# A change to a kernel

A Trainium2 kernel in Tile for eight cores. Each change is traced through the code before it is run; then its result is given, and at the end why.

## The inputs

From the reference program:

~~~python
kernel_name = 'mk_adj_preln_d4_adj_r2_cc2d4e'
~~~

The reference program's inputs, by name, type and shape, before any split over the cores:

~~~text
x: bfloat16 [8, 1024, 128]
adj: bfloat16 [8, 1024, 1024]
L0_gnn_eps: bfloat16 [1]
L0_gnn_W1: bfloat16 [128, 256]
L0_gnn_b1: bfloat16 [256]
L0_gnn_W2: bfloat16 [256, 128]
L0_gnn_b2: bfloat16 [128]
L1_gnn_W: bfloat16 [128, 128]
L1_gnn_b: bfloat16 [128]
L2_gnn_W_q: bfloat16 [128, 128]
L2_gnn_W_k: bfloat16 [128, 128]
L2_gnn_W_v: bfloat16 [128, 128]
L2_gnn_W_e: bfloat16 [8, 1]
L2_gnn_W_o: bfloat16 [128, 128]
L3_gnn_W: bfloat16 [4, 128, 128]
L3_gnn_w1: bfloat16 [4, 128]
L3_gnn_b1: bfloat16 [4]
L3_gnn_w2: bfloat16 [4, 128]
L3_gnn_b2: bfloat16 [4]
L3_gnn_alpha: bfloat16 [4]
L3_gnn_bias: bfloat16 [4, 128]
~~~

## The kernel

This version passes the check below. Lines that stand in the diff are not repeated here, as marked.

~~~python
import concourse.bass as bass
import concourse.tile as tile
from concourse import mybir
from concourse.masks import make_identity
from concourse.kernels.custom_comms.mesh import tile_mesh_allgather_device
F32 = mybir.dt.float32
BF = mybir.dt.bfloat16
ALU = mybir.AluOpType
ACT = mybir.ActivationFunctionType
AX = mybir.AxisListType
P = 128
NT = 8
N = 1024
D = 128
HW = 512
def input_shard_spec():
    core = ("core_a", "core_b", "hbm")
    return {"x": (core, None, None), "adj": (core, None, None)}
def kernel(tc, ins, outs):
    nc = tc.nc
    out = outs[0]
    from contextlib import ExitStack
    with ExitStack() as st:
        cp = st.enter_context(tc.tile_pool(name="const", bufs=1))
        wk = st.enter_context(tc.tile_pool(name="work", bufs=2))
        sm = st.enter_context(tc.tile_pool(name="small", bufs=4))
        ps = st.enter_context(tc.tile_pool(name="psum", bufs=1, space=bass.MemoryType.PSUM))
        ET_ = mybir.EngineType
        yb, every = body(tc, nc, ins, out, cp, wk, sm, ps, lambda: tc.manual_schedule(engines={ET_.PE, ET_.Activation, ET_.DVE}))
        gather(tc, nc, out, yb, every)
def body(tc, nc, ins, out, cp, wk, sm, ps, manual):
    V, S, G, T = nc.vector, nc.scalar, nc.gpsimd, nc.tensor
    def big(dt=F32, shape=None):
        return ps.tile(shape or [P, 1024], dt, name="S", tag="S", bufs=3)
    def small(dt=F32, shape=None, tag=None):
        return ps.tile(shape or [P, 512], dt, name="A", tag="A", bufs=2)
    idb = cp.tile([P, P], BF, name="idb")
    make_identity(nc, idb[:])
    ones = cp.tile([P, P], BF, name="ones")
    G.memset(ones[:], 1.0)
    epsc = cp.tile([P, 1], F32, name="epsc")
    V.memset(epsc[:], 1e-5)
    wrm = cp.tile([P, HW], BF, name="wrm")
    V.memset(wrm[:], 0.001)
    S.preload_act_table_set("natural_log_exp_and_others")
    xb = cp.tile([P, NT, D], BF, name="xb", tag="xb")
    xin = ins["x"][0].rearrange("(a p b) d -> p a b d", a=2, p=P, b=4)
    adj = ins["adj"][0].rearrange("(a p b) m -> a b p m", a=2, p=P, b=4)
    adjN = cp.tile([P, NT, N], BF, name="adjN", tag="adjN")
    W1 = cp.tile([P, 256], BF, name="W1")
    W2 = cp.tile([P, 2, D], BF, name="W2")
    L1W = cp.tile([P, D], BF, name="L1W")
    Wqkvo = cp.tile([P, 4, D], BF, name="Wqkvo")
    W3 = cp.tile([P, 4, D], BF, name="W3")
    sv = cp.tile([P, 23], BF, name="sv")
    b2 = cp.tile([P, D], BF, name="b2")
    l1b = cp.tile([P, D], BF, name="l1b")
    biasb = cp.tile([P, 512], BF, name="biasb")
    w12 = cp.tile([P, 2, 4], BF, name="w12")
    def ld(o, i):
        nc.sync.dma_start(out=o, in_=i)
    def lda(t):
        ld(adjN[:, t, :], adj[t // 4, t % 4])
    ld(xb[:].rearrange("p (a b) d -> p a b d", a=2), xin)
    lda(0)
    ld(sv[:, 0:1], ins["L0_gnn_eps"][:].partition_broadcast(P))
    lda(1)
    ld(sv[:, 1:3], ins["L0_gnn_b1"].rearrange("(k p) -> p k", p=P))
    lda(2)
    ld(b2[:], ins["L0_gnn_b2"][:].partition_broadcast(P))
    lda(3)
    ld(W1[:], ins["L0_gnn_W1"][:, :])
    lda(4)
    ld(W2[:], ins["L0_gnn_W2"].rearrange("(k p) d -> p k d", p=P))
    lda(5)
    lda(6)
    lda(7)
    ld(L1W[:], ins["L1_gnn_W"][:, :])
    for i, nm in enumerate(("q", "k", "v", "o")):
        ld(Wqkvo[:, i, :], ins["L2_gnn_W_" + nm][:, :])
    ld(l1b[:], ins["L1_gnn_b"][:].partition_broadcast(P))
    ld(sv[:, 3:11], ins["L2_gnn_W_e"].rearrange("h o -> (h o)").partition_broadcast(P))
    ld(sv[:, 11:15], ins["L3_gnn_alpha"][:].partition_broadcast(P))
    ld(sv[:, 15:19], ins["L3_gnn_b1"][:].partition_broadcast(P))
    ld(sv[:, 19:23], ins["L3_gnn_b2"][:].partition_broadcast(P))
    ld(W3[:], ins["L3_gnn_W"].rearrange("h f o -> f h o"))
    ld(w12[:, 0, :], ins["L3_gnn_w1"].rearrange("h o -> o h"))
# ... lines 88 to 103 stand in the diff
        rs = sm.tile([P, NT], F32, name="rs")
        S.activation(rs[:, :nt], lnv[:, :nt], ACT.Exp, scale=-0.5)
        return rs
    def ln_nm(mv, rs, t0, nt, extra=None):
        if extra is not None:
            V.tensor_tensor(rs[:, :nt], rs[:, :nt], extra[:, t0:t0 + nt], op=ALU.mult)
        nm = sm.tile([P, NT], F32, name="nm")
        V.scalar_tensor_tensor(nm[:, :nt], mv[:, :nt, 0], -1.0, rs[:, :nt], op0=ALU.mult, op1=ALU.mult)
        return nm
    def ln_apply(dst, src, t0, nt, rs, nm, nact=2):
        ys = []
        for k in range(nt):
            t = t0 + k
            if k < nact:
                S.activation(dst[:, t, 0:D], src[:, t, :], ACT.Relu, bias=nm[:, k:k + 1], scale=rs[:, k:k + 1])
            else:
                y = sm.tile([P, D], F32, name="lny")
                V.tensor_scalar(y[:], src[:, t, :], rs[:, k:k + 1], nm[:, k:k + 1], op0=ALU.mult, op1=ALU.add)
                ys.append((t, y))
        for t, y in ys:
            V.tensor_scalar(dst[:, t, 0:D], y[:], 0.0, None, op0=ALU.max)
    h0 = cp.tile([P, NT, D], BF, name="h0", tag="hA")
    adjT = cp.tile([P, NT, N], BF, name="adjT")
    svf = cp.tile([P, 23], F32, name="svf")
    eps1, we, al = svf[:, 0:1], svf[:, 3:11], svf[:, 11:15]
    b1 = svf[:, 1:3]
    epsI = cp.tile([P, P], BF, name="epsI")
    weI = cp.tile([P, 8, P], BF, name="weI")
    wT = cp.tile([P, 5, D], BF, name="wT")
    o1 = cp.tile([P, 2, N], BF, name="o1", tag="zp")
    h1 = cp.tile([P, NT, D], BF, name="h1")
    h0T = cp.tile([P, N], BF, name="h0T", tag="h0T")
    deg = cp.tile([P, NT], F32, name="deg")
    dpos = cp.tile([P, NT], F32, name="dpos")
    dinv = cp.tile([P, NT], F32, name="dinv")
    amax = cp.tile([P, NT], BF, name="amax")
    G.tensor_copy(out=svf[:, 0:3], in_=sv[:, 0:3])
    G.tensor_tensor(xs[:], xb[:], b2[:].unsqueeze(1).to_broadcast([P, NT, D]), op=ALU.add)
    def colblk(a, t, b):
        return a[:, t, :].rearrange("p (a q b) -> p a b q", a=2, q=P, b=4)[:, b // 4, b % 4, :]
    def Tst(t):
        pt = small(BF, [P, NT, P])
        for b in range(NT):
            T.transpose(pt[:, b, :], colblk(adjN, t, b), idb[:])
        return pt
    def Tev(t, pt):
        if t % 2 == 0:
            S.copy(out=adjT[:, :, t * P:(t + 1) * P], in_=pt[:])
        else:
            V.tensor_copy(out=adjT[:, :, t * P:(t + 1) * P], in_=pt[:])
    pag = big()
    pdb = big(F32, [P, 2, 512])
    pcc = big(F32, [P, NT, D])
    def Ast(c):
        c0 = c * 256
        pa = pag[:, c0:c0 + 256]
        for m in range(NT):
            T.matmul(pa, lhsT=h0[:, m, :], rhs=adjT[:, m, c0:c0 + 256], start=(m == 0), stop=(m == NT - 1))
            if m < 2:
                T.matmul(pag[:, c0 + m * P:c0 + (m + 1) * P], lhsT=h0[:, 2 * c + m, :], rhs=epsI[:], start=False, stop=False, skip_group_check=True)
    def Aev(c):
        c0 = c * 256
        S.copy(out=h0T[:, c0:c0 + 256], in_=pag[:, c0:c0 + 256])
    def Dmm(c):
        for t in (2 * c, 2 * c + 1):
            for m in range(NT):
                T.matmul(pdb[:, 0, t:t + 1], lhsT=adjT[:, m, t * P:(t + 1) * P], rhs=ones[:, 0:1], start=(m == 0), stop=(m == NT - 1))
    def Dst():
        V.tensor_scalar(deg[:], pdb[:, 0, 0:NT], 1.0, None, op0=ALU.add)
        V.tensor_scalar(dpos[:], deg[:], 0.0, None, op0=ALU.is_gt)
        V.tensor_scalar(dinv[:], deg[:], 1e-18, None, op0=ALU.max)
        S.activation(dinv[:], dinv[:], ACT.Ln)
        S.activation(dinv[:], dinv[:], ACT.Exp, scale=-0.5)
    def Dfin():
        V.tensor_tensor(dinv[:], dinv[:], dpos[:], op=ALU.mult)
    def Bst(c):
        c0 = c * 256
        pa = pdb[:, 1, :].rearrange("p (k n) -> p k n", k=2)
        for k in range(2):
            T.matmul(pa[:, k, :], lhsT=W1[:, k * P:(k + 1) * P], rhs=h0T[:, c0:c0 + 256], start=True, stop=True)
        S.activation(o1[:, 0, c0:c0 + 256], pa[:, 0, :], ACT.Relu, bias=b1[:, 0:1])
        V.tensor_scalar(o1[:, 1, c0:c0 + 256], pa[:, 1, :], b1[:, 1:2], 0.0, op0=ALU.add, op1=ALU.max)
    def Cst(c):
        cs = slice(2 * c, 2 * c + 2)
        for t in (2 * c, 2 * c + 1):
            for k in range(2):
                T.matmul(pcc[:, t, :], lhsT=o1[:, k, t * P:(t + 1) * P], rhs=W2[:, k, :], start=(k == 0), stop=(k == 1))
        V.tensor_tensor(xs[:, cs, :], xs[:, cs, :], pcc[:, cs, :], op=ALU.add)
    def Mx(t):
        m1 = wk.tile([P, 512], BF, name="m1")
        V.tensor_tensor(m1[:], adjN[:, t, 0:512], adjN[:, t, 512:1024], op=ALU.max)
        m2 = wk.tile([P, 256], BF, name="m2")
        V.tensor_tensor(m2[:], m1[:, 0:256], m1[:, 256:512], op=ALU.max)
        V.reduce_max(amax[:, t:t + 1], m2[:], axis=AX.X)
    qkw = cp.tile([P, 2, 2, 4, 32], BF, name="qkw")
    G.memset(qkw[:], 0.0)
    wTr = wT[:].rearrange("p w (g h d) -> p w g h d", g=2, h=4)
    a1T = cp.tile([P, N], BF, name="a1T", tag="aggT")
    h2 = cp.tile([P, NT, D], BF, name="h2", tag="hA")
    h2T = cp.tile([P, N], BF, name="h2T")
    qk = cp.tile([P, 2, 2, N], BF, name="qk", tag="qk")
    vx = cp.tile([P, NT, 8, 17], BF, name="vx")
    maskT = cp.tile([P, NT, N], BF, name="maskT")
    def mask(j):
        V.tensor_scalar(maskT[:, j, :], adjT[:, j, :], 0.0, None, op0=ALU.not_equal)
    def warm(n, ps_):
        for _ in range(n):
            T.matmul(ps_, lhsT=wrm[:, 0:P], rhs=wrm[:], start=True, stop=True)
    def early():
        warm(8, pdb[:, 1, :])
        p0 = Tst(0)
        p1 = Tst(1)
        m0 = ln_bn(xb, 0, 4)
        s0 = ln_rs(m0, 4)
        m1 = ln_bn(xb, 4, 4)
        n0 = ln_nm(m0, s0, 0, 4)
        ln_apply(h0, xb, 0, 4, s0, n0)
        s1 = ln_rs(m1, 4)
        warm(2, pdb[:, 1, :])
        Tev(0, p0)
        n1 = ln_nm(m1, s1, 4, 4)
        Tev(1, p1)
        ln_apply(h0, xb, 4, 4, s1, n1)
        p2 = Tst(2)
        p3 = Tst(3)
        V.scalar_tensor_tensor(epsI[:], idb[:], eps1, idb[:], op0=ALU.mult, op1=ALU.add)
        Tev(2, p2)
        Tev(3, p3)
        Ast(0)
        p4 = Tst(4)
        Aev(0)
        p5 = Tst(5)
        Tev(4, p4)
        Tev(5, p5)
        Bst(0)
        Ast(1)
        p6 = Tst(6)
        Aev(1)
        Cst(0)
        p7 = Tst(7)
# ... lines 244 to 277 stand in the diff
                T.matmul(pa1[:, nh * HW:(nh + 1) * HW], lhsT=h1[:, m, :], rhs=adjT[:, m, nh * HW:(nh + 1) * HW], start=(m == 0), stop=(m == NT - 1))
            if m < 7:
                T.matmul(pa1[:, m * P:(m + 1) * P], lhsT=h1[:, m, :], rhs=idb[:], start=False, stop=False, skip_group_check=True)
            if m == 6:
# ... lines 282 to 287 stand in the diff
            agg1(m)
        V.tensor_scalar(qkw[:, 0, :, :, 0:16], wTr[:, 0], 0.25, None, op0=ALU.mult)
        V.tensor_copy(out=qkw[:, 1, :, :, 0:16], in_=wTr[:, 1])
        for j in range(5):
            mask(j)
        Mx(0)
        V.tensor_copy(out=a1T[:, 0:HW], in_=pa1[:, 0:HW])
        S.copy(out=a1T[:, HW:N], in_=pa1[:, HW:N])
        pl1 = big(F32, [P, NT, D])
        def W1st(hf):
            for t in range(hf * 4, hf * 4 + 4):
                T.matmul(pl1[:, t, :], lhsT=a1T[:, t * P:(t + 1) * P], rhs=wT[:, 4, :], start=True, stop=True)
        def l1t(hf, a, b, tmp=None):
            t0 = hf * 4
            if tmp is None:
                tmp = wk.tile([P, 4, D], F32, name="l1tmp", bufs=1)
            for t in range(t0 + a, t0 + b):
                V.scalar_tensor_tensor(tmp[:, t - t0, :], pl1[:, t, :], dinv[:, t:t + 1], l1b[:], op0=ALU.mult, op1=ALU.add)
            return tmp
        def l1x(hf, tmp):
# ... lines 308 to 315 stand in the diff
        warm(12, pdb[:, 1, :])
        t1_ = l1t(1, 0, 2)
        nA = ln_nm(mA, sA, 0, 4)
        ln_apply(h2, xs, 0, 4, sA, nA, 2)
        l1t(1, 2, 4, t1_)
        transpose_rows(h2T, h2, 0, 4)
        l1x(1, t1_)
        mB = ln_bn(xs, 4, 4)
        qkst(0, 0)
        sB = ln_rs(mB, 4)
        vst(0)
        nB = ln_nm(mB, sB, 4, 4)
        ln_apply(h2, xs, 4, 4, sB, nB, 2)
    G.tensor_copy(out=svf[:, 3:23], in_=sv[:, 3:23])
    for h in range(8):
        G.tensor_scalar(weI[:, h, :], idb[:], we[:, h:h + 1], None, op0=ALU.mult)
    G.memset(vx[:, :, :, 16:17], 1.0)
    def transpose_rows(dst, src, t0, nt, act=False):
        pt = small(BF, [P, NT, P])
        for t in range(t0, t0 + nt):
            T.transpose(pt[:, t - t0, :], src[:, t, 0:D], idb[:])
        (S.copy if act else V.tensor_copy)(out=dst[:, t0 * P:(t0 + nt) * P], in_=pt[:, :nt, :].rearrange("p a b -> p (a b)"))
    def qkst(hf, g):
        sl = slice(hf * HW, (hf + 1) * HW)
        pa = big(F32, [P, 2, 512])
        for w in range(2):
            T.matmul(pa[:, w, :], lhsT=qkw[:, w, g].rearrange("p h d -> p (h d)"), rhs=h2T[:, sl], start=True, stop=True)
        if g == 0:
            V.tensor_copy(out=qk[:, g, 0, sl], in_=pa[:, 0])
            S.copy(out=qk[:, g, 1, sl], in_=pa[:, 1])
        else:
            S.copy(out=qk[:, g, :, sl], in_=pa[:])
    def vst(hf):
        pa = small(F32, [P, 4, 8, 16])
        for q in range(4):
            t = hf * 4 + q
            T.matmul(pa[:, q].rearrange("p h d -> p (h d)"), lhsT=h2T[:, t * P:(t + 1) * P], rhs=wT[:, 2, :], start=True, stop=True)
        V.tensor_copy(out=vx[:, hf * 4:hf * 4 + 4, :, 0:16], in_=pa[:])
    amd = cp.tile([P, NT, P], BF, name="amd", tag="zm")
    amB = cp.tile([P, N], BF, name="amB", tag="h0T")
    dfT = cp.tile([P, NT, N], BF, name="dfT", tag="adjN")
    MT = cp.tile([P, NT, N], BF, name="MT")
    ET = cp.tile([P, NT, N], BF, name="ET")
    W3T = cp.tile([P, 4, D], BF, name="W3T")
    ww1 = cp.tile([P, 4, P], BF, name="ww1")
    ww1f = cp.tile([P, 4], F32, name="ww1f")
    ww2 = cp.tile([P, 4], BF, name="ww2")
    w3s = cp.tile([P, 4, D], BF, name="w3s")
    w3a = cp.tile([P, 4, D], BF, name="w3a")
    oma = cp.tile([P, 4], F32, name="oma")
    i4 = cp.tile([P, 4, P], BF, name="i4")
    G.tensor_copy(out=i4[:], in_=idb[:].unsqueeze(1).to_broadcast([P, 4, P]))
    row0 = cp.tile([P, P], BF, name="row0")
    G.memset(row0[:], 0.0)
    G.memset(row0[0:1, :], 1.0)
    qI = cp.tile([P, P], BF, name="qI")
    bsum = cp.tile([P, 4], F32, name="bsum")
    h3 = cp.tile([P, NT, D + 1], BF, name="h3")
    G.memset(h3[:, :, D:D + 1], 1.0)
    h3T = cp.tile([P, N], BF, name="h3T")
    fts = cp.tile([P, NT, 4, D + 1], BF, name="fts")
    rB = cp.tile([P, 4, N], BF, name="rB")
    tj = cp.tile([P, NT, 4], F32, name="tj")
    vj = cp.tile([P, NT, 4], F32, name="vj")
    def w3prep1():
        pw = small(BF, [P, NT, P])
        for h in range(4):
            T.transpose(pw[:, h, :], W3[:, h, :], idb[:])
        V.tensor_copy(out=W3T[:], in_=pw[:, 0:4, :])
    def w3prep2():
        pf = small(F32, [P, 2, 4])
        for w in range(2):
            for h in range(4):
                T.matmul(pf[:, w, h:h + 1], lhsT=W3T[:, h, :], rhs=w12[:, w, h:h + 1], start=True, stop=True)
        V.tensor_copy(out=ww1f[:], in_=pf[:, 0, :])
        V.tensor_copy(out=ww2[:], in_=pf[:, 1, :])
        G.tensor_copy(out=ww1[:], in_=ww1f[:].unsqueeze(2).to_broadcast([P, 4, P]))
    def w3prep3():
        V.tensor_scalar(oma[:], al, -1.0, 1.0, op0=ALU.mult, op1=ALU.add)
        for h in range(4):
            V.tensor_scalar(w3s[:, h, :], W3[:, h, :], oma[:, h:h + 1], None, op0=ALU.mult)
    def w3prep4():
        for h in range(4):
            V.tensor_scalar(w3a[:, h, :], W3[:, h, :], al[:, h:h + 1], None, op0=ALU.mult)
        V.tensor_scalar(qI[:], idb[:], 0.25, None, op0=ALU.mult)
        V.tensor_tensor(bsum[:], svf[:, 15:19], svf[:, 19:23], op=ALU.add)
    def amx1():
        G.tensor_copy(out=amd[:], in_=amax[:].unsqueeze(2).to_broadcast([P, NT, P]))
    def amx2(hf):
        pm = small()
        for t in range(4):
            T.matmul(pm[:, t * P:(t + 1) * P], lhsT=amd[:, hf * 4 + t, :], rhs=idb[:], start=True, stop=True)
        V.tensor_copy(out=amB[:, hf * HW:(hf + 1) * HW], in_=pm[:])
    def dft(j):
        G.tensor_tensor(dfT[:, j, :], adjT[:, j, :], amB[:], op=ALU.subtract)
    def mtq(j):
        S.activation(MT[:, j, 0:HW], dfT[:, j, 0:HW], ACT.Exp, scale=1e9)
    fill = {}
    def at(step, f):
        fill.setdefault(step, []).append(f)
    at(0, lambda: transpose_rows(h2T, h2, 4, 4, act=True))
    at(1, lambda: qkst(1, 0))
    at(1, lambda: vst(1))
    at(1, lambda: mask(5))
    at(2, lambda: (mask(6), mask(7)))
    at(3, lambda: qkst(0, 1))
    at(5, lambda: qkst(1, 1))
    for i, st_ in enumerate((4, 6, 7, 9, 10, 12, 13)):
        at(st_, lambda t=1 + i: Mx(t))
    at(5, w3prep1)
    at(8, w3prep2)
    at(8, w3prep3)
    at(11, w3prep4)
    at(14, amx1)
    at(16, lambda: amx2(0))
    at(17, lambda: (amx2(1), [dft(j) for j in range(NT)]))
    for j in range(4):
        at(24 + j, lambda j=j: mtq(j))
    for i in range(5):
        at(27 + i, lambda i=i: prework(i // 2, i % 2, True))
# ... lines 436 to 496 stand in the diff
        epi = None
        cur = {}
        def flush_av():
            ih, g, j, ws = pends.pop(0)
# ... lines 501 to 518 stand in the diff
            for g in range(2):
                for j in range(NT):
                    prs = [big(F32, [P, 2, 512]) for _ in range(2)]
                    for hh in range(4):
                        T.matmul(prs[hh // 2][:, hh % 2, :], lhsT=weI[:, g * 4 + hh, :], rhs=adjT[:, j, isl], start=True, stop=False)
# ... lines 524 to 534 stand in the diff
                        S.activation(e[:], prs[pr][:], ACT.Exp)
                        w = wk.tile([P, 2, 512], BF, name="w", tag="w", bufs=6)
# ... lines 537 to 565 stand in the diff
        off = [0, 129, 512, 641]
        for j in range(NT):
# ... lines 568 to 658 stand in the diff
def gather(tc, nc, out, yb, every):
    qs = [nc.scalar, nc.sync]
    tile_mesh_allgather_device(tc, every[:], yb[:].rearrange("p t d -> p (t d)"), "R P F -> S P R F", replica_groups=[list(range(8))])
    ov = out.rearrange("r (a p b) d -> r p a (b d)", a=2, p=P, b=4)
    for r in range(8):
        qs[r % 2].dma_start(out=ov[r], in_=every[:, r, :].rearrange("p (a f) -> p a f", a=2))
~~~

## The check

Each version is built for the chip and then run in the instruction-level simulator with its race detector on. The run must end, and the outputs must be finite and agree with the reference within bounds. A version can fail by a data race, a semaphore race, a deadlock, NaN or inf, wrong values, a read of memory that it has not written, or a refusal by the build. The simulator fills memory that was never written with NaN and refuses most reads of bytes that still belong to an earlier tile. Tile gives a tile its slot at its first write; tiles of one tag take their slots in the order in which the code first writes them, while other ready work may be reordered; a deadlock over slots is found when the kernel is built.

## Change 1, to the kernel above

~~~diff
--- before.py
+++ after.py
@@ -88,16 +88,20 @@
     ld(w12[:, 1, :], ins["L3_gnn_w2"].rearrange("h o -> o h"))
     ld(biasb[:], ins["L3_gnn_bias"].rearrange("h o -> (h o)").partition_broadcast(P))
     xs = cp.tile([P, NT, D], F32, name="xs")
-    def ln_bn(src, t0, nt):
-        mv = sm.tile([P, NT, 2], F32, name="mv")
+    def ln_bn1(src, t0, nt):
         bss = []
         for t in range(t0, t0 + nt):
-            bs = sm.tile([P, 6], F32, name="bs", bufs=5)
+            bs = sm.tile([P, 6], F32, name="bs", bufs=9)
             V.bn_stats(out=bs[:], in_=src[:, t, :])
             bss.append(bs)
-        for k in range(nt):
+        return bss
+    def ln_ag(bss):
+        mv = sm.tile([P, NT, 2], F32, name="mv")
+        for k in range(len(bss)):
             V.bn_aggr(out=mv[:, k, :], in_=bss[k][:])
         return mv
+    def ln_bn(src, t0, nt):
+        return ln_ag(ln_bn1(src, t0, nt))
     def ln_rs(mv, nt):
         lnv = sm.tile([P, NT], F32, name="lnv")
         S.activation(lnv[:, :nt], mv[:, :nt, 1], ACT.Ln, bias=epsc[:])
@@ -244,34 +248,37 @@
         Tev(6, p6)
         Tev(7, p7)
         Bst(1)
+        bA = ln_bn1(xs, 0, 2)
         Ast(2)
-        Dmm(0)
         Aev(2)
         Cst(1)
+        Dmm(0)
+        Bst(2)
+        bA += ln_bn1(xs, 2, 2)
+        Ast(3)
+        Aev(3)
         Dmm(1)
-        Bst(2)
-        Ast(3)
+        Cst(2)
+        Bst(3)
         Dmm(2)
-        mA = ln_bn(xs, 0, 4)
-        Aev(3)
         Dmm(3)
-        Cst(2)
+        bB = ln_bn1(xs, 4, 2)
         Dst()
-        Bst(3)
+        mA = ln_ag(bA)
         sA = ln_rs(mA, 4)
-        warm(4, pdb[:, 1, :])
+        Dfin()
+        Cst(3)
+        nA = ln_nm(mA, sA, 0, 4, dinv)
         pw = small(BF, [P, NT, P])
         T.transpose(pw[:, 4, :], L1W[:], idb[:])
         for i in range(4):
             T.transpose(pw[:, i, :], Wqkvo[:, i, :], idb[:])
-        Dfin()
-        Cst(3)
-        warm(6, pdb[:, 1, :])
-        nA = ln_nm(mA, sA, 0, 4, dinv)
+        warm(3, pdb[:, 1, :])
         ln_apply(h1, xs, 0, 4, sA, nA, 3)
-        mB = ln_bn(xs, 4, 4)
+        bB += ln_bn1(xs, 6, 2)
+        mB = ln_ag(bB)
+        sB = ln_rs(mB, 4)
         S.copy(out=wT[:], in_=pw[:, 0:5, :])
-        sB = ln_rs(mB, 4)
         pa1 = big()
         def agg1(m):
             for nh in range(2):
@@ -282,6 +289,7 @@
                 T.matmul(pa1[:, 7 * P:8 * P], lhsT=h1[:, 7, :], rhs=idb[:], start=False, stop=False, skip_group_check=True)
         for m in range(4):
             agg1(m)
+        warm(4, pdb[:, 1, :])
         nB = ln_nm(mB, sB, 4, 4, dinv)
         ln_apply(h1, xs, 4, 4, sB, nB)
         for m in range(4, NT):
@@ -308,8 +316,8 @@
             hs = slice(hf * 4, hf * 4 + 4)
             V.scalar_tensor_tensor(xs[:, hs, :], tmp[:], 0.0, xs[:, hs, :], op0=ALU.max, op1=ALU.add)
         W1st(0)
+        t0_ = l1t(0, 0, 4)
         W1st(1)
-        t0_ = l1t(0, 0, 4)
         l1x(0, t0_)
         mA = ln_bn(xs, 0, 4)
         sA = ln_rs(mA, 4)
@@ -436,61 +444,99 @@
     def epilogue(ih, att):
         t0 = ih * 4
         last = ih == 1
-        pt = small(BF, [P, 4, P])
+        ts = slice(t0, t0 + 4)
+        cs = slice(t0 * P, (t0 + 4) * P)
+        pt = small(BF, [P, NT, P])
         for q in range(4):
             T.transpose(pt[:, q, :], att[:, q, :], idb[:])
-        aT = wk.tile([P, 4, P], BF, name="aT")
-        V.tensor_copy(out=aT[:], in_=pt[:])
+        yield
+        aT = wk.tile([P, 4, P], BF, name="aT", bufs=1)
+        V.tensor_copy(out=aT[:], in_=pt[:, 0:4, :])
         yield
         po = small(F32, [P, 4, D])
         for q in range(4):
             T.matmul(po[:, q, :], lhsT=aT[:, q, :], rhs=wT[:, 3, :], start=True, stop=True)
-        V.tensor_tensor(xs[:, t0:t0 + 4, :], xs[:, t0:t0 + 4, :], po[:], op=ALU.add)
+        yield
+        V.tensor_tensor(xs[:, ts, :], xs[:, ts, :], po[:], op=ALU.add)
+        yield
         yield
         mv = ln_bn(xs, t0, 4)
         yield
+        yield
         rs = ln_rs(mv, 4)
+        yield
+        yield
         nm = ln_nm(mv, rs, t0, 4)
         ln_apply(h3, xs, t0, 4, rs, nm, 2 if last else 0)
-        yield
-        transpose_rows(h3T, h3, t0, 4)
-        G.tensor_scalar(xs[:, t0:t0 + 4, :], xs[:, t0:t0 + 4, :], -1.0, None, op0=ALU.add)
+        G.tensor_scalar(xs[:, ts, :], xs[:, ts, :], -1.0, None, op0=ALU.add)
+        yield
+        pt = small(BF, [P, NT, P])
+        for q in range(4):
+            T.transpose(pt[:, q, :], h3[:, t0 + q, 0:D], idb[:])
+        yield
+        V.tensor_copy(out=h3T[:, cs], in_=pt[:, 0:4, :].rearrange("p a b -> p (a b)"))
         yield
         pf2 = small(F32, [P, 4, 4])
         for q in range(4):
-            t = t0 + q
-            T.matmul(pf2[:, q, :], lhsT=h3T[:, t * P:(t + 1) * P], rhs=ww2[:], start=True, stop=True)
-        S.activation(vj[:, t0:t0 + 4, :], pf2[:], ACT.Exp, scale=0.2)
+            T.matmul(pf2[:, q, :], lhsT=h3T[:, (t0 + q) * P:(t0 + q + 1) * P], rhs=ww2[:], start=True, stop=True)
+        if last:
+            prb = [big(F32, [P, 2, 512]) for _ in range(2)]
+            for h in range(4):
+                T.matmul(prb[h // 2][:, h % 2, :], lhsT=ww1[:, h, :], rhs=h3T[:, cs], start=True, stop=True)
+        yield
+        S.activation(vj[:, ts, :], pf2[:], ACT.Exp, scale=0.2)
         f2b = sm.tile([P, 4, 4], F32, name="f2b")
         V.tensor_tensor(f2b[:], pf2[:], bsum[:].unsqueeze(1).to_broadcast([P, 4, 4]), op=ALU.add)
-        S.activation(tj[:, t0:t0 + 4, :], f2b[:], ACT.Exp, scale=0.8)
-        V.tensor_copy(out=fts[:, t0:t0 + 4, :, D:D + 1], in_=vj[:, t0:t0 + 4, :].unsqueeze(3))
-        yield
+        S.activation(tj[:, ts, :], f2b[:], ACT.Exp, scale=0.8)
+        V.tensor_copy(out=fts[:, ts, :, D:D + 1], in_=vj[:, ts, :].unsqueeze(3))
+        yield
+        if last:
+            pfb = [big(F32, [P, 2, 512])]
         for h in range(4):
-            pp = small(F32, [P, 512])
-            T.matmul(pp[:], lhsT=ww1[:, h, :], rhs=h3T[:, t0 * P:(t0 + 4) * P], start=True, stop=True)
-            S.activation(rB[:, h, t0 * P:(t0 + 4) * P], pp[:], ACT.Exp, scale=0.8)
-            if h % 2:
+            if not last:
+                pp = small(F32, [P, 512])
+                T.matmul(pp[:], lhsT=ww1[:, h, :], rhs=h3T[:, cs], start=True, stop=True)
                 yield
-        for t in range(t0, t0 + 4):
-            pp = small(F32, [P, 4, D])
-            pf_ = pp[:].rearrange("p h d -> p (h d)")
-            T.matmul(pf_, lhsT=h3T[:, t * P:(t + 1) * P], rhs=w3a[:].rearrange("p h d -> p (h d)"), start=True, stop=False)
-            T.matmul(pf_, lhsT=row0[:], rhs=biasb[:], start=False, stop=True)
-            V.tensor_tensor(fts[:, t, :, 0:D], pp[:], vj[:, t, :].unsqueeze(2).to_broadcast([P, 4, D]), op=ALU.mult)
-            if t % 2:
+                S.activation(rB[:, h, cs], pp[:], ACT.Exp, scale=0.8)
                 yield
-    def unit_dve(ih, h, jp, name, tag, bufs, pool=False):
+        for q in range(4):
+            t = t0 + q
+            if last:
+                if q == 2:
+                    yield
+                    S.activation(rB[:, 0:2, cs], prb[0][:], ACT.Exp, scale=0.8)
+                    S.activation(rB[:, 2:4, cs], prb[1][:], ACT.Exp, scale=0.8)
+                    yield
+                    pfb.append(big(F32, [P, 2, 512]))
+                pp = pfb[q // 2][:, q % 2, :]
+            else:
+                pt_ = small(F32, [P, 512])
+                pp = pt_[:]
+            T.matmul(pp, lhsT=h3T[:, t * P:(t + 1) * P], rhs=w3a[:].rearrange("p h d -> p (h d)"), start=True, stop=False)
+            T.matmul(pp, lhsT=row0[:], rhs=biasb[:], start=False, stop=True)
+            if not last:
+                yield
+                V.tensor_tensor(fts[:, t, :, 0:D], pp.rearrange("p (h d) -> p h d", h=4), vj[:, t, :].unsqueeze(2).to_broadcast([P, 4, D]), op=ALU.mult)
+                yield
+        if last:
+            yield
+            for q in range(4):
+                V.tensor_tensor(fts[:, t0 + q, :, 0:D], pfb[q // 2][:, q % 2, :].rearrange("p (h d) -> p h d", h=4), vj[:, t0 + q, :].unsqueeze(2).to_broadcast([P, 4, D]), op=ALU.mult)
+            yield
+    def unit_u(ih, h, jp):
         isl = slice(ih * HW, (ih + 1) * HW)
         u = wk.tile([P, 2, 512], BF, name="u", tag="e", bufs=4)
         for k in range(2):
             V.tensor_scalar(u[:, k, :], rB[:, h, isl], tj[:, jp * 2 + k, h:h + 1], 1.0, op0=ALU.mult, op1=ALU.max)
+        return u
+    def unit_w(ih, jp, u, name, tag, bufs, pool=False):
+        isl = slice(ih * HW, (ih + 1) * HW)
         w = wk.tile([P, 2, 512], BF, name=name, tag=tag, bufs=bufs)
         (G if pool else V).tensor_tensor(w[:], u[:], MT[:, jp * 2:jp * 2 + 2, isl], op=ALU.mult)
         return w
     pre = {}
     def prework(h, jp, pool=False):
-        pre[h, jp] = unit_dve(0, h, jp, "wa", "wa", 8, pool)
+        pre[h, jp] = unit_w(0, jp, unit_u(0, h, jp), "wa", "wa", 8, pool)
     with manual():
         early()
         pends = []
@@ -501,18 +547,16 @@
             if j == 0:
                 cur["pA"] = small(F32, [P, 4, 4, 17])
                 if g == 0:
-                    cur["att"] = wk.tile([P, 4, D], BF, name="att")
+                    cur["att"] = wk.tile([P, 4, D], BF, name="att", bufs=1)
             pA, att = cur["pA"], cur["att"]
             for hh in range(4):
                 for it in range(4):
                     T.matmul(pA[:, it, hh, :], lhsT=ws[hh // 2][:, hh % 2, it * P:(it + 1) * P], rhs=vx[:, j, g * 4 + hh, :], start=(j == 0 and hh == 0 and it == 0), stop=(j == NT - 1), skip_group_check=True)
-            if j == NT - 1:
-                rc = sm.tile([P, 4, 4, 1], F32, name="rc")
-                V.reciprocal(rc[:], pA[:, :, :, 16:17])
-                V.tensor_tensor(att[:, :, g * 64:(g + 1) * 64].rearrange("p a (h d) -> p a h d", h=4), pA[:, :, :, 0:16], rc[:].to_broadcast([P, 4, 4, 16]), op=ALU.mult)
-                if g == 1:
-                    return epilogue(ih, att)
-            return None
+            return (ih, g, pA, att) if j == NT - 1 else None
+        def normalise(ih, g, pA, att):
+            rc = sm.tile([P, 4, 4, 1], F32, name="rc")
+            V.reciprocal(rc[:], pA[:, :, :, 16:17])
+            V.tensor_tensor(att[:, :, g * 64:(g + 1) * 64].rearrange("p a (h d) -> p a h d", h=4), pA[:, :, :, 0:16], rc[:].to_broadcast([P, 4, 4, 16]), op=ALU.mult)
         step = 0
         for ih in range(2):
             isl = slice(ih * HW, (ih + 1) * HW)
@@ -524,11 +568,9 @@
                     for hh in range(4):
                         r = 32 * hh
                         T.matmul(prs[hh // 2][:, hh % 2, :], lhsT=qk[r:r + 32, g, 1, j * P:(j + 1) * P], rhs=qk[r:r + 32, g, 0, isl], start=False, stop=True, tile_position=(r, 0))
-                    ne = None
-                    if len(pends) == 2:
-                        ne = flush_av()
-                        if ne is not None:
-                            epi = ne
+                    done = flush_av() if len(pends) == 2 else None
+                    if epi is not None:
+                        next(epi, None)
                     ws = []
                     for pr in range(2):
                         e = wk.tile([P, 2, 512], BF, name="e", tag="e", bufs=4)
@@ -537,29 +579,57 @@
                         V.tensor_tensor(w[:], e[:], maskT[:, j, isl].unsqueeze(1).to_broadcast([P, 2, 512]), op=ALU.mult)
                         ws.append(w)
                     pends.append((ih, g, j, ws))
-                    if epi is not None and ne is None and next(epi, 1) == 1:
+                    if epi is not None and next(epi, 1) == 1:
                         epi = None
+                    if done:
+                        normalise(*done)
+                        if done[1] == 1:
+                            epi = epilogue(done[0], done[3])
+                            cur["skip"] = True
                     for f in fill.get(step, []):
                         f()
+                    if cur.pop("skip", False):
+                        pass
                     step += 1
+                    if done and done[1] == 1:
+                        first = epi
+                        def lead(gen):
+                            yield
+                            yield from gen
+                        epi = lead(first)
         flush_av()
-        epi = flush_av()
-        n = 0
-        jm = 0
+        normalise(*flush_av())
+        epi = epilogue(1, cur["att"])
+        def mt(j):
+            sl_ = slice(0, N) if j >= 4 else slice(HW, N)
+            S.activation(MT[:, j, sl_], dfT[:, j, sl_], ACT.Exp, scale=1e9)
+        next(epi)
         todo = [(h, jp) for h in range(4) for jp in range(2)][5:]
+        for j in range(6):
+            mt(j)
+        next(epi)
+        next(epi)
+        u0 = unit_u(0, *todo[0])
+        next(epi)
+        next(epi)
+        next(epi)
+        pre[todo[0]] = unit_w(0, todo[0][1], u0, "wa", "wa", 8)
+        next(epi)
+        next(epi)
+        mt(6)
+        mt(7)
+        next(epi)
+        next(epi)
+        next(epi)
+        u1 = unit_u(0, *todo[1])
+        next(epi)
+        next(epi)
+        pre[todo[1]] = unit_w(0, todo[1][1], u1, "wa", "wa", 8)
+        next(epi)
+        u2 = unit_u(0, *todo[2])
+        pre[todo[2]] = unit_w(0, todo[2][1], u2, "wa", "wa", 8)
         for _ in epi:
-            n += 1
-            if todo and n >= 1:
-                prework(*todo.pop(0))
-            if jm < NT and n not in (3, 5, 6):
-                sl_ = slice(0, N) if jm >= 4 else slice(HW, N)
-                S.activation(MT[:, jm, sl_], dfT[:, jm, sl_], ACT.Exp, scale=1e9)
-                jm += 1
-        for jm in range(jm, NT):
-            sl_ = slice(0, N) if jm >= 4 else slice(HW, N)
-            S.activation(MT[:, jm, sl_], dfT[:, jm, sl_], ACT.Exp, scale=1e9)
-        for q_ in todo:
-            prework(*q_)
+            pass
         base = cp.tile([P, NT, 4, D], BF, name="base", tag="qk")
         GT = cp.tile([P, N], BF, name="GT", tag="aggT")
         yb = cp.tile([P, NT, D], BF, name="yb", tag="xb")
@@ -568,91 +638,125 @@
             S.activation(ET[:, j, :], dfT[:, j, :], ACT.Exp)
         def view4(pz):
             return pz[:].rearrange("p (b f) -> p b f", b=2)[:, :, 0:258].rearrange("p b (q f) -> p b q f", q=2)
-        def gstage(ih):
+        gs = {}
+        def g1(ih):
             pg = big()
+            gs["pg", ih] = pg
             for j in range(NT):
                 for q in range(4):
                     t = ih * 4 + q
                     T.matmul(pg[:, off[q]:off[q] + 129], lhsT=ET[:, j, t * P:(t + 1) * P], rhs=h3[:, j, :], start=(j == 0 and q in (0, 2)), stop=(j == NT - 1), skip_group_check=True)
+        def g2(ih):
+            pg = gs["pg", ih]
             rg = sm.tile([P, 2, 2, 1], F32, name="rg")
             V.reciprocal(rg[:], view4(pg)[:, :, :, 128:129])
             gn = wk.tile([P, 4, D], BF, name="gn", bufs=1)
             V.tensor_tensor(gn[:].rearrange("p (b q) d -> p b q d", b=2), view4(pg)[:, :, :, 0:128], rg[:].to_broadcast([P, 2, 2, 128]), op=ALU.mult)
+            gs["gn", ih] = gn
+        def g3(ih):
             pt = small(BF, [P, NT, P])
             for q in range(4):
-                T.transpose(pt[:, q, :], gn[:, q, :], idb[:])
+                T.transpose(pt[:, q, :], gs["gn", ih][:, q, :], idb[:])
             S.copy(out=GT[:, ih * HW:(ih + 1) * HW], in_=pt[:, 0:4, :].rearrange("p a b -> p (a b)"))
-            for q in range(4):
-                t = ih * 4 + q
-                pb = small()
-                T.matmul(pb[:], lhsT=GT[:, t * P:(t + 1) * P], rhs=w3s[:].rearrange("p h d -> p (h d)"), start=True, stop=False)
-                T.matmul(pb[:], lhsT=h3T[:, t * P:(t + 1) * P], rhs=i4[:].rearrange("p h d -> p (h d)"), start=False, stop=True)
-                S.copy(out=base[:, t].rearrange("p h d -> p (h d)"), in_=pb[:])
+        def g4(ih, q):
+            t = ih * 4 + q
+            pb = small()
+            T.matmul(pb[:], lhsT=GT[:, t * P:(t + 1) * P], rhs=w3s[:].rearrange("p h d -> p (h d)"), start=True, stop=False)
+            T.matmul(pb[:], lhsT=h3T[:, t * P:(t + 1) * P], rhs=i4[:].rearrange("p h d -> p (h d)"), start=False, stop=True)
+            S.copy(out=base[:, t].rearrange("p h d -> p (h d)"), in_=pb[:])
         zps = {}
-        def fin1(ih, h, pz):
+        def fin1(ih, h):
+            pz = zps["pz", ih, h]
             sc = sm.tile([P, 2, 2, 1], F32, name="sc")
             V.reciprocal(sc[:], view4(pz)[:, :, :, 128:129])
-            zs = wk.tile([P, 4, D], BF, name="zs")
+            zs = wk.tile([P, 4, D], BF, name="zs", bufs=3)
             for q in range(4):
                 S.activation(zs[:, q, :], pz[:, off[q]:off[q] + 128], ACT.Copy, scale=sc[:, q // 2, q % 2, :])
-            zps["zs", h] = zs
-        def fin2(ih, h, pz):
+            zps["zs", ih, h] = zs
+        def fin2(ih, h):
             z = wk.tile([P, 4, D], BF, name="z")
-            V.tensor_tensor(z[:], zps["zs", h][:], base[:, ih * 4:ih * 4 + 4, h, :], op=ALU.add)
+            V.tensor_tensor(z[:], zps["zs", ih, h][:], base[:, ih * 4:ih * 4 + 4, h, :], op=ALU.add)
             ez = wk.tile([P, 4, D], BF, name="ez")
             S.activation(ez[:], z[:], ACT.Exp)
-            zps["z", h], zps["ez", h] = z, ez
-        def fin3(ih, h, pz):
+            zps["z", ih, h], zps["ez", ih, h] = z, ez
+        def fin3(ih, h):
             if h == 0:
                 zps["p"] = cp.tile([P, 4, 4, D], BF, name="zp", tag="zp", bufs=1)
                 zps["m"] = cp.tile([P, 4, 4, D], BF, name="zm", tag="zm", bufs=1)
                 zps["y"] = small()
             zp, zm, py = zps["p"], zps["m"], zps["y"]
-            V.tensor_scalar(zp[:, h], zps["z", h][:], 0.0, None, op0=ALU.max)
-            V.tensor_scalar(zm[:, h], zps["ez", h][:], 1.0, None, op0=ALU.min)
+            V.tensor_scalar(zp[:, h], zps["z", ih, h][:], 0.0, None, op0=ALU.max)
+            V.tensor_scalar(zm[:, h], zps["ez", ih, h][:], 1.0, None, op0=ALU.min)
             T.matmul(py[:], lhsT=qI[:], rhs=zp[:, h].rearrange("p q d -> p (q d)"), start=(h == 0), stop=False)
             T.matmul(py[:], lhsT=qI[:], rhs=zm[:, h].rearrange("p q d -> p (q d)"), start=False, stop=(h == 3))
             if h == 3:
                 V.tensor_tensor(yb[:, ih * 4:ih * 4 + 4, :], xs[:, ih * 4:ih * 4 + 4, :], py[:].rearrange("p (q d) -> p q d", q=4), op=ALU.add)
-        def mains(pz, h, jp, w, first, last):
-            for k in range(2):
-                j = jp * 2 + k
-                for q in range(4):
-                    T.matmul(pz[:, off[q]:off[q] + 129], lhsT=w[:, k, q * P:(q + 1) * P], rhs=fts[:, j, h, :], start=(first and k == 0 and q in (0, 2)), stop=(last and k == 1), skip_group_check=True)
-        evs = {}
-        lastp = [0]
-        pos = [0]
-        def tick():
-            for f in evs.pop(pos[0], []):
+        def mains(ih, h, seq):
+            pz = big()
+            zps["pz", ih, h] = pz
+            for n_, jp in enumerate(seq):
+                w = W[ih, h, jp]
+                for k in range(2):
+                    j = jp * 2 + k
+                    for q in range(4):
+                        T.matmul(pz[:, off[q]:off[q] + 129], lhsT=w[:, k, q * P:(q + 1) * P], rhs=fts[:, j, h, :], start=(n_ == 0 and k == 0 and q in (0, 2)), stop=(n_ == 3 and k == 1), skip_group_check=True)
+        W = {(0, h, jp): pre[h, jp] for h in range(4) for jp in range(2)}
+        U0 = [(0, 1, 2, 1), (0, 0, 2, 0), (0, 0, 3, 0), (0, 1, 3, 0), (0, 3, 2, 1), (0, 2, 2, 0), (0, 2, 3, 0), (0, 3, 3, 0)]
+        U1 = [(0, 0, 1), (0, 1, 0), (1, 0, 1), (0, 2, 0), (0, 3, 0), (1, 1, 0), (2, 0, 1), (1, 2, 0), (1, 3, 0), (2, 1, 0), (3, 0, 1), (2, 2, 0), (2, 3, 0), (3, 1, 0), (3, 2, 0), (3, 3, 0)]
+        units = U0 + [(1,) + u_ for u_ in U1]
+        ev = {}
+        def at3(pos, f, *a_):
+            ev.setdefault(pos, []).append(lambda: f(*a_))
+        at3(3, mains, 0, 0, (0, 1, 2, 3))
+        at3(3, g1, 0)
+        at3(4, fin1, 0, 0)
+        at3(4, mains, 0, 1, (0, 1, 3, 2))
+        at3(5, g2, 0)
+        at3(6, fin1, 0, 1)
+        at3(6, g3, 0)
+        at3(7, mains, 0, 2, (0, 1, 2, 3))
+        at3(7, g4, 0, 0)
+        at3(7, g4, 0, 1)
+        at3(8, g4, 0, 2)
+        at3(8, g4, 0, 3)
+        at3(8, fin1, 0, 2)
+        at3(8, mains, 0, 3, (0, 1, 3, 2))
+        at3(9, fin2, 0, 0)
+        at3(9, g1, 1)
+        at3(10, fin1, 0, 3)
+        at3(10, fin3, 0, 0)
+        at3(10, fin2, 0, 1)
+        at3(11, g2, 1)
+        at3(11, fin3, 0, 1)
+        at3(11, fin2, 0, 2)
+        at3(12, fin3, 0, 2)
+        at3(12, g3, 1)
+        at3(12, fin2, 0, 3)
+        at3(13, fin3, 0, 3)
+        at3(13, g4, 1, 0)
+        at3(13, g4, 1, 1)
+        at3(14, g4, 1, 2)
+        at3(14, g4, 1, 3)
+        for h, p_ in ((0, 13), (1, 17), (2, 21), (3, 24)):
+            at3(p_, mains, 1, h, (1, 2, 3, 0))
+            at3(p_ + 1, fin1, 1, h)
+            at3(p_ + 2, fin2, 1, h)
+            at3(p_ + 3, fin3, 1, h)
+        pu = None
+        n = 0
+        while n < len(units) or pu is not None or ev:
+            if n < len(units):
+                u_ = units[n]
+                nu = (u_, unit_u(*u_[:3]))
+            else:
+                nu = None
+            if pu is not None:
+                (ih, h, jp, pool), u = pu
+                W[ih, h, jp] = unit_w(ih, jp, u, "w3", "w", 6, bool(pool))
+            pu = nu
+            for f in ev.pop(n, []):
                 f()
-            pos[0] += 1
-        for ih in range(2):
-            for h in range(4):
-                order = [2, 3] if ih == 0 else [0, 1, 2, 3]
-                ws = {jp: pre[h, jp] for jp in range(2)} if ih == 0 else {}
-                usepool = order[0] if h < 3 else None
-                for jp in order:
-                    ws[jp] = unit_dve(ih, h, jp, "w3", "w", 6, pool=(jp == usepool))
-                    tick()
-                pz = big()
-                seq = [jp for jp in range(4) if jp != usepool]
-                if usepool is not None:
-                    seq.append(usepool)
-                for n_, jp in enumerate(seq):
-                    mains(pz, h, jp, ws[jp], n_ == 0, n_ == 3)
-                if ih == 0 and h == 1:
-                    gstage(0)
-                p = max(pos[0], lastp[0] + 1)
-                if ih == 0 and h < 2:
-                    p = 4 + h
-                lastp[0] = p
-                args = (ih, h, pz)
-                for k_, f in enumerate((fin1, fin2, fin3)):
-                    evs.setdefault(p + k_ + 1, []).append(lambda f=f, args=args: f(*args))
-                if ih == 0 and h == 3:
-                    evs.setdefault(p + 3, []).append(lambda: gstage(1))
-        while evs:
-            tick()
+            n += 1
     qs = [nc.scalar, nc.sync]
     every = cp.tile([P, 8, NT * D], BF, name="every", tag="adjN")
     return yb, every
~~~

### Trace

1. Hunks in order.
- LN statistics split into `ln_bn1`/`ln_ag`; tag `bs` goes from 5 to 9 slots.
- `early()` reorders Ast/Aev/Cst/Dmm/Bst and bn_stats over `pag`, `pdb`, `pcc`, `xs`, with one `pw` in tag A; `warm(4)` is added on `pdb` bank 1 between `agg1` calls.
- `l1t(0, 0, 4)` moves ahead of `W1st(1)` (`pl1`, `l1tmp`).
- `epilogue` gains many yields; its `last` form uses tag S tiles `prb`, `pfb`. `unit_dve` splits into `unit_u`/`unit_w`.
- `flush_av` returns a tuple, `normalise` is separate, and `att` has 1 slot.
- The attention step advances `epi` twice and wraps it in `lead`.
- The tail is hand-sequenced with `next(epi)`.
- The final phase runs from an `at3` table over `units` (tags `w`, `wa`, `e`, S, A; buffers `fts`, `base`, `GT`).

2. Tag `bs`: does any use hold more than 9? bA takes 2, then 2 more, and bB takes 2 before `mA = ln_ag(bA)`. Six are live, and afterwards bB reaches 4. Each bn_stats follows its update of `xs`: tiles 0,1 after `Cst(0)`, 2,3 after `Cst(1)`, 4,5 after `Cst(2)`, 6,7 after `Cst(3)`, all on the vector engine. Closed.

3. `early()` in PSUM: `pdb` bank 0 takes the Dmm columns and bank 1 takes Bst and warm. Each Dmm column group is eight consecutive matmuls with its own start. The Trainium skill's PSUM page says a start clears bits over the bank but not data, so finished columns survive. `warm(4, pdb[:, 1, :])` between `agg1(3)` and `agg1(4)` touches neither bank of `pa1`. `Dfin()` precedes the `ln_nm` that reads `dinv`. `pl1` is two banks, and `l1t(0, 0, 4)` reads only tiles 0 to 3, written by `W1st(0)`. `l1tmp` is consumed by `l1x(0, t0_)` before the next tile. No fault here.

4. When does the first epilogue start? Steps run 0 to 31 (2 × 2 × 8). Step 0 enters with 0 pending items, step 1 with 1, step 2 with 2. Thus item k is flushed at step k+2. Item 15, (ih 0, g 1, j 7), is flushed at step 17; `done[1] == 1` creates `epilogue(0, ...)`, and the end of step 17 sets `epi = lead(first)`. Its first advance is in step 18.

5. Slots of tag A from step 18: pA for ih 1 is first written in that step's flush, after the old pA was normalised at step 17 and `amx2(1)` was copied out. The epilogue holds at most one other A tile at a time. At 25b the first `pp` takes the slot of `pf2`, read at 25a; `normalise` then frees pA and step 26's flush takes it. No fill after step 17 needs an A tile. `att` is rewritten only at step 25, while the transposes of the old one are at 18. No cycle of slots appears.

6. How many advances does `epilogue(0)` get? Each step calls `next(epi, None)` and `next(epi, 1)`. Steps 18 to 31 are 14 steps, so 28 advances. `lead` has its own `yield` first, which uses one. That leaves 27.

7. How many segments does the non-last form hold, one per yield? 1 transposes; 2 `aT`; 3 `po`; 4 `xs` add; 5 empty; 6 `ln_bn`; 7 empty; 8 `ln_rs`; 9 empty; 10 `ln_nm` and `ln_apply`; 11 transposes of `h3`; 12 copy to `h3T`; 13 `pf2`; 14 `vj`, `tj`, `fts` column D. The h loop has two yields per head, matmul then `S.activation(rB[:, h, cs], ...)`: 15 to 22. The q loop has two yields per q, matmul then `V.tensor_tensor(fts[:, t, :, 0:D], ...)`: 23/24 for q 0, 25/26 for q 1, 27/28 for q 2, 29/30 for q 3. The total is 30.

8. Do 27 advances suffice? First trip: 18a is spent in `lead`, 18b is segment 1. Middle: 25a is segment 14, 29a is segment 22. Last: 31a is segment 26, the write of `fts` for q 1; 31b is segment 27, the matmul for q 2. Segments 28, 29 and 30 have not run when the loop ends.

9. Does anything drain them? After the loop come `flush_av()`, `normalise(*flush_av())`, and `epi = epilogue(1, cur["att"])`. This drops the suspended generator. `first` names only the same generator and is never advanced again. The closing `for _ in epi:` drains `epilogue(1)` only. The loop body's lines are all printed between file and diff, and none advances it elsewhere.

10. Who else writes `fts[:, 2, :, 0:D]` and `fts[:, 3, :, 0:D]`? `epilogue(1)` has t0 = 4 and writes tiles 4 to 7. Column D of tiles 0 to 3 was written in segment 14. `fts` is its own tile in a one-slot pool, with no memset. So these elements are never written.

11. Who reads them? `at3(3, mains, 0, 0, (0, 1, 2, 3))`: with jp = 1, j is 2 and 3, `rhs=fts[:, j, h, :]` of 129 columns. The matmul therefore takes 128 unwritten columns on every schedule, and all later `mains` do the same. The values would go on through `pz`, `zs`, `z` into `yb`.

12. Remaining places. `prework` at step 27 needs `rB` head 0 (26a), at 29 head 1 (27a), at 31 head 2 (28a): written. Tag `wa` holds 5 + 3 = 8 tiles. In the last epilogue `prb` takes two S slots and `pfb[0]` the third; `pfb[1]` is written after both `prb` reads. In the final phase `mains(1, 0)` at 13 needs units 8, 9, 11, 12, whose w tiles exist by n = 13; at most 5 or 6 tiles of tag `w` are live. At position 24 unit 23's w is made just before the events. None of these blocks.

13. Weighing: the build finds no slot cycle in the printed order, so the run should reach phase three. The certain fault is the first `mains` reading `fts` tiles 2 and 3, which nothing wrote, since 27 of 30 segments ran. The forecast is a read of never-written memory.

Verdict before the run: it reads memory that it has not written, or goes out of bounds (chance of passing: 4 in 100).

### Result

The version read memory that it had not written, or went out of bounds.

~~~text
concourse.bass_interp.WorkerFailure: Worker process crashed during simulation: 1 (exit code 1), 2 (exit code 1), 3 (exit code 1), 4 (exit code 1), 5 (exit code 1), 6 (exit code 1), 7 (exit code 1), 8 (exit code 1)
Worker 1 raised RuntimeError: Attempt to read data for sbuf tensor fts_217 (id: 61) accessed memory that's partially uninitialized
(The other workers' errors are in this exception's `raised`, and on stderr.)
~~~

## Trying a fix

Steps 8 to 11 found it: `fts_217` in the message is `fts`. Segments 28 to 30 of `epilogue(0)` are dropped when `epi` is rebound, and the first `mains` reads tiles 2 and 3. The suspended generator must be drained before that rebinding.

~~~diff
--- before.py
+++ after.py
@@ -600,4 +600,6 @@
         flush_av()
         normalise(*flush_av())
+        for _ in epi:
+            pass
         epi = epilogue(1, cur["att"])
         def mt(j):
~~~

The added loop runs the three remaining segments: the multiply for q 2, then the matmuls and multiply for q 3, so tiles 0 to 3 of `fts` are complete. `normalise` has already read the last `pA`, so two tag A slots suffice. The later `w` units peak at five live tiles, and `W` entries exist before each `mains`. The remaining risk is a fault that the crash hid in the final phase or its numbers. Chance of passing: 88 in 100.

The patched version passed the check.

The run confirms that the drain closes the fault and that no second one shows in the check; the patched version was not run on a chip. The patch cures the fault, since the missing `fts` values are now computed. It takes back nothing of the change: the last three segments of `epilogue(0)`, which did not run before, now follow the attention loop. A drain before `normalise(*flush_av())` would do as well.

## Why change 1 failed

The deciding rule is Python's generator semantics, seen in the code: the body runs only as far as it is advanced, and rebinding the variable drops the rest. Before the change, the form had 10 yields and one advance in each of steps 18 to 28, so 11 advances finished it.

The fault is real on a chip too: these values are never computed, so leftover bytes enter the sums behind every output, at least wherever the weight in `w` is not zero.

The trace in hindsight. The forecast was right. Steps 6 to 9 decided it, and their figures hold when recounted. Step 12's "at most 5 or 6" covers the recounted maximum of 5 live w tiles. The first result already bears out steps 5 and 12 on the build, which finds no slot cycle, since the simulation started.

To carry over. When work is spread over generator segments advanced by a loop, count the advances, including any wrapper's own `yield`, against the segments, and check that the variable is drained before it is reassigned.
